# A change to a kernel

A Trainium2 kernel in raw Bass. Each change is traced through the code before it is run; then its result is given, and at the end why.

## The inputs

The reference program's inputs, by name, type and shape:

~~~text
r_dense_x: float32 [2048, 13]
r_lS_i: int32 [26, 2048]
L0_rec_lS_o: int32 [26, 4096]
L0_rec_emb_W: float32 [26, 12500, 128]
L0_rec_bot_w0: float32 [512, 13]
L0_rec_bot_b0: float32 [512]
L0_rec_bot_w1: float32 [256, 512]
L0_rec_bot_b1: float32 [256]
L0_rec_bot_w2: float32 [128, 256]
L0_rec_bot_b2: float32 [128]
L0_rec_top_w0: float32 [1024, 479]
L0_rec_top_b0: float32 [1024]
L0_rec_top_w1: float32 [1024, 1024]
L0_rec_top_b1: float32 [1024]
L0_rec_top_w2: float32 [1, 1024]
L0_rec_top_b2: float32 [1]
~~~

## The kernel

This version passes the check below.

~~~python
import concourse.bass as bass
from concourse import mybir
from contextlib import ExitStack
F32, F32R = mybir.dt.float32, mybir.dt.float32r
I32, U32 = mybir.dt.int32, mybir.dt.uint32
ACT, ALU = mybir.ActivationFunctionType, mybir.AluOpType
P = 128
BATCH, TABLES, ROWS, D = 2048, 26, 12500, 128
DENSE, BOT1, BOT2 = 13, 512, 256
TOP = 1024
TILE = 256
TILES = BATCH // TILE
HALVES = TILE // P
GROUPS = TILE // 4
PITCH = 32
FEATURES = TABLES + 1
DOT_ROWS = 3 * PITCH + FEATURES
M1, M2, MT = BOT1 // P, BOT2 // P, TOP // P
ROUND = 512
ROUNDS = BATCH // ROUND
WIDTH = [FEATURES - 1 - 2 * a for a in range(TABLES // 2)]
START = [sum(WIDTH[:a]) for a in range(TABLES // 2)]
HALF_PAIRS = sum(WIDTH)
PAIR_PITCH = 192
UNITS = [(4 * u, min(4, TABLES - 4 * u)) for u in range(7)]
NU = len(UNITS)
NT = BATCH // P
BY_ROW = TABLES - 1
FIRST_BY_ROW = 5
TILES_BY_ROW = (NT - FIRST_BY_ROW + 1) // 2
AT_ONCE = 32
COL_B1, COL_B2, COL_LAST = 0, M2, M2 + 1
COLUMNS = COL_LAST + 1
STAGED = 1024
SLOTS = 4
def bottom(r):
    layer0 = [("bottom0", 2 * r + 2, (r + 1) % 3), ("bottom0", 2 * r + 3, (r + 2) % 3)]
    if r == ROUNDS - 1:
        return [("bottom1", r, r % 3), ("turn", 6), ("bottom2", r, r % 3)]
    return [layer0[0], ("bottom1", r, r % 3), layer0[1], ("turn", 2 * r), ("split", 5 + r),
            ("half", r + 1, (r + 1) % 3), ("turn", 2 * r + 1), ("bottom2", r, r % 3)]
PROLOGUE = (
    [("split", 0), ("split", 1), ("split", 2), ("bottom0", 0, 2), ("bottom0", 1, 1), ("half", 0, 0),
     ("split", 3), ("zeros",), ("split", 4)]
    + bottom(0) + bottom(1) + bottom(2) + bottom(3)
    + [("x in vecs",), ("x",), ("split", 8)])
PHASE = [
    ("left", 5), ("dot", 0), ("dot", 1), ("dot", 2), ("turn", 0), ("dot", 3), ("left", 6),
    ("pairs", 0), ("pairs", 1), ("turn", 1), ("left", 7), ("flat",), ("x part",),
    ("flat part", 0), ("turn", 2), ("flat part", 1), ("x in vecs",), ("z turn", 0), ("turn", 3), ("z turn", 1),
    ("part", 0), ("part", 1), ("part", 2), ("turn", 4), ("x",), ("part", 3), ("part", 4), ("turn", 5), ("turn", 6)]
SPLITS_AFTER = {("dot", 0): 9, ("dot", 1): 10, ("dot", 2): 11, ("dot", 3): 12, ("pairs", 1): 13, ("flat",): 14,
                ("flat part", 0): 15, ("flat part", 1): 16}
FIRST = sum(([s, ("split", SPLITS_AFTER[s])] if s in SPLITS_AFTER else [s] for s in PHASE if s[0] != "left"), [])
LAST = ([s for s in PHASE if s[0] not in ("turn", "x in vecs", "x")]
        + [("part", 5), ("part", 6), ("part", 7)])
STEP = 4
LOOP_FROM = 4
LOOPED = (NT - LOOP_FROM) // STEP
def freed_by(steps, at):
    for kind, *n in reversed(steps[:at]):
        if kind in ("bottom0", "bottom1", "bottom2") and n[1] == steps[at][2]:
            return kind, n[0]
    return None
class Tile:
    def __init__(self, number, loop=None):
        self.number, self.loop = number, loop
    def count(self, each, plus):
        return self.both(STEP * each, each * self.number + plus)
    def both(self, each_loop, plus):
        return plus if self.loop is None else self.loop * each_loop + plus
    def turned(self, n, plus=0):
        return self.both(NU * STEP // 2, NU * (self.number // 2) + n // 2 + plus)
    @property
    def half(self):
        return self.number % 2
    @property
    def pair(self):
        return self.both(STEP // 2, self.number // 2)
def dlrm(nc, indices, tables, dense, bot_w0, bot_w1, bot_w2, top_w0, top_w1, columns, top_b1, top_w2, out):
    table_rows = tables.rearrange("t r d -> (t r) d")
    ctx = ExitStack()
    with ctx:
        def sb(name, shape, dt):
            return ctx.enter_context(nc.sbuf_tensor(name, shape, dt))
        def sem(name):
            return ctx.enter_context(nc.semaphore(name))
        staged = sb("staged", [P, SLOTS, STAGED], F32)
        z_rows = sb("z_rows", [P, 2, TOP // 2], F32)
        z0 = sb("z0", [P, 2, MT, P], F32R)
        w_top1_at = (nc.sbuf_base + 31) // 32 * 32
        sb("w_top1_region", [P, 2 * MT * TOP], F32)
        w_top1 = nc.alloc_sbuf_tensor_at("w_top1", [P, 2, MT, TOP], F32R, offset=w_top1_at)
        next_at = [w_top1_at]
        def early(name, shape, dt=F32R):
            at = next_at[0]
            words = 1
            for n in shape[1:]:
                words *= n
            next_at[0] += 4 * words
            return nc.alloc_sbuf_tensor_at(name, shape, dt, offset=at)
        w_bot0 = early("w_bot0", [96, BOT1])
        dense_hlh = early("dense_hlh", [96, BATCH])
        w_bot1 = early("w_bot1", [P, 2, M1, BOT2])
        w_bot2 = early("w_bot2", [P, 2, M2, D])
        h0 = early("h0", [P, 2, 2, M1, ROUND])
        h1 = early("h1", [P, 2, M2, ROUND])
        relu = early("relu", [P, 2, ROUND], F32)
        assert next_at[0] <= w_top1_at + 8 * MT * TOP
        ring = sb("ring", [P, TABLES, D], F32)
        vecs = sb("vecs", [P, GROUPS, 4, PITCH], F32)
        dots = sb("dots", [P, TABLES, PITCH], F32)
        spare = sb("spare", [P, 2, D], F32)
        row_list = sb("row_list", [1, TILES_BY_ROW * P], I32)
        row_lists = nc.dram_tensor("row_lists", (TILES_BY_ROW, P), I32, kind="Internal").ap()
        w_top0 = sb("w_top0", [P, 2, 4, TOP], F32R)
        x_all = sb("x_all", [P, BATCH], F32)
        x = sb("x", [P, 2, P], F32R)
        flat_a = sb("flat_a", [P, 2, 2, P], F32R)
        flat_b = sb("flat_b", [P, 2, P], F32R)
        pairs = sb("pairs", [P, 4, PAIR_PITCH], F32)
        wrapped = sb("wrapped", [P, TOP // 2], I32)
        weighed = sb("weighed", [P, 2, TOP // 2], F32)
        sums = sb("sums", [P, 2], F32)
        b1_rows = sb("b1_rows", [P, 2, TOP // 2], F32)
        w2_rows = sb("w2_rows", [P, 2, TOP // 2], F32)
        logits = sb("logits", [P, BATCH // P], F32)
        probs = sb("probs", [P, BATCH // P], F32)
        half_logit, probs_last = sb("half_logit", [P, 1], F32), sb("probs_last", [P, 1], F32)
        rows = sb("rows", [P, NT, TABLES], I32)
        cols = sb("cols", [P, COLUMNS], F32)
        ident = sb("ident", [P, P], F32)
        wrap = wrapped[:, :]
        base = weighed[:, :, :].bitcast(I32).rearrange("p a n -> p (a n)")
        turned = [ctx.enter_context(nc.psum_tensor(f"turned{n}", [P, 4, P], F32)) for n in range(2)]
        banks = [ctx.enter_context(nc.psum_tensor(f"banks{n}", [P, 2, 512], F32)) for n in range(3)]
        first_idx_in = sem("first_idx_in")
        idx_in, cols_in, rows_in = sem("idx_in"), sem("cols_in"), sem("rows_in")
        raw_in = [sem(f"raw_in{n}") for n in range(SLOTS)]
        high_made, low_made = sem("high_made"), sem("low_made")
        const_made = sem("const_made")
        zero_made = sem("zero_made")
        rows_step = sem("rows_step")
        gathered = [sem(f"gathered{u}") for u in range(NU)]
        turns = sem("turns")
        lists_out, list_in = sem("lists_out"), sem("list_in")
        rows_by_sp = [sem(f"rows_by_sp{n}") for n in range(2)]
        act_kept, dve_kept = sem("act_kept"), sem("dve_kept")
        x_kept = sem("x_kept")
        x_high, x_low = sem("x_high"), sem("x_low")
        bottom0_filled, h0_high, h0_low = sem("bottom0_filled"), sem("h0_high"), sem("h0_low")
        bottom1_filled, h1_high, h1_low = sem("bottom1_filled"), sem("h1_high"), sem("h1_low")
        relu_made = sem("relu_made")
        bottom2_filled, x_made = sem("bottom2_filled"), sem("x_made")
        dots_filled, dots_act, dots_dve = sem("dots_filled"), sem("dots_act"), sem("dots_dve")
        pairs_filled, pairs_act, pairs_dve = sem("pairs_filled"), sem("pairs_act"), sem("pairs_dve")
        flat_filled, flat_high, flat_low = sem("flat_filled"), sem("flat_high"), sem("flat_low")
        top0_filled, z_kept = sem("top0_filled"), sem("z_kept")
        zt_filled, zt_high, zt_low = sem("zt_filled"), sem("zt_high"), sem("zt_low")
        top1_filled, hidden_made, weighed_made = sem("top1_filled"), sem("hidden_made"), sem("weighed_made")
        half_logit_made, logit_made = sem("half_logit_made"), sem("logit_made")
        probs_made, last_probs_made, sent = sem("probs_made"), sem("last_probs_made"), sem("sent")
        RAW = ([("bot0", 0, 96, BOT1), ("dense", 0, 96, STAGED), ("bot1", 0, P, M1 * BOT2),
                ("bot2", 0, P, M2 * D), ("dense", 1, 96, STAGED)]
               + [("top0", k, P, TOP) for k in range(4)] + [("top1", k, P, TOP) for k in range(MT)])
        RAW_DMAS = [3 if nrows == 96 else 1 for _, _, nrows, _ in RAW]
        def raw_parts(n):
            kind, k, nrows, ncols = RAW[n]
            slot = staged[0:nrows, n % SLOTS, 0:ncols]
            if kind == "bot0":
                return slot, w_bot0[:, :], None
            if kind == "dense":
                return slot, dense_hlh[:, k * STAGED:(k + 1) * STAGED], None
            if kind in ("bot1", "bot2"):
                w = w_bot1 if kind == "bot1" else w_bot2
                return slot, *(w[:, s, :, :].rearrange("p k m -> p (k m)") for s in range(2))
            w = w_top0 if kind == "top0" else w_top1
            return slot, w[:, 0, k, :], w[:, 1, k, :]
        def raw_count(n):
            return 16 * sum(RAW_DMAS[n % SLOTS:n + 1:SLOTS])
        def vecs_out(tile, u):
            first, count = UNITS[u]
            groups = vecs[:, PITCH * tile.half:PITCH * tile.half + PITCH, :, 1 + first:1 + first + count]
            return groups.rearrange("p g q f -> p f q g")
        def turned_in(n, u):
            return turned[n % 2][:, 0:UNITS[u][1], :].rearrange("p f (q g) -> p f q g", q=4)
        def dots_in(src, q):
            groups = src[32 * q:32 * q + (32 if q < 3 else FEATURES), :, :].rearrange("i b (g c) -> i (b g) c", g=4)
            return groups[:, :, q * TABLES:(q + 1) * TABLES]
        def dots_out(n, q):
            return dots[32 * q:32 * q + (32 if q < 3 else FEATURES), :, 8 * n:8 * n + 8].rearrange("i j g -> i g j")
        def pairs_in(src, bank, a):
            block_ = src[0:2 * PITCH, bank, :].rearrange("p (a q i) -> p a q i", a=4, q=4)
            return block_[:, a % 4, :, 2 * a + 1:FEATURES]
        def pairs_out(a):
            return pairs[0:2 * PITCH, :, START[a]:START[a] + WIDTH[a]]
        def flat_a_in(src):
            return src[:, 0, 0:2 * P].rearrange("p (q e g) -> p e q g", q=4, e=2)
        def flat_a_out(s):
            return flat_a[:, s, :, :].rearrange("p e (q g) -> p e q g", q=4)
        def flat_b_in(src, e):
            return src[64:128, 1, 0:2 * P].rearrange("p (q e g) -> p e q g", q=4, e=2)[:, e]
        def flat_b_out(s, e):
            return by_q(flat_b[64 * e:64 * e + 64, s, :])
        def by_q(samples):
            return samples.rearrange("p (q g) -> p q g", q=4)
        def x_in_vecs(tile):
            return vecs[:, PITCH * tile.half:PITCH * tile.half + PITCH, :, 0].rearrange("p g q -> p q g")
        def x_of(tile):
            pair = x_all[:, bass.ds(tile.pair * TILE, TILE)]
            return pair.rearrange("p (q h g) -> p h q g", q=4, h=2)[:, tile.half]
        def zt_in(c):
            return A[:, c, :].rearrange("p (m s) -> p m s", m=4)
        def z0_of(c, s):
            return z0[:, s, 4 * c:4 * c + 4, :]
        def last_out(a, e):
            return out[64 * a + 32:64 * a + 64, 2 * (TILES - 1) + e:2 * (TILES - 1) + e + 1]
        def last_probs(a, e):
            return probs_last[64 * e + 32 * a:64 * e + 32 * a + 32, :]
        A, B, C = banks
        dot_banks = (A, B, A, B)
        pair_banks = (A, B)
        block = ctx.enter_context(nc.Block())
        @block.sync
        def _(sp):
            for arrived, halves in ((first_idx_in, slice(0, HALVES)), (idx_in, slice(HALVES, TILES * HALVES))):
                sp.dma_start(rows[:, halves, :], indices[:, halves, :]).then_inc(arrived, 16)
            for n, (kind, k, nrows, ncols) in enumerate(RAW):
                if n >= SLOTS:
                    sp.wait_ge(low_made, n - SLOTS + 1)
                if kind in ("bot0", "dense"):
                    src = bot_w0 if kind == "bot0" else dense[:, k * STAGED:(k + 1) * STAGED]
                    for c in range(3):
                        sp.dma_start(staged[32 * c:32 * c + 32, n % SLOTS, 0:ncols], src)\
                          .then_inc(raw_in[n % SLOTS], 16)
                else:
                    src = {"bot1": bot_w1, "bot2": bot_w2}.get(kind)
                    if src is None:
                        src = (top_w0 if kind == "top0" else top_w1)[:, k, :]
                    sp.dma_start(staged[:, n % SLOTS, 0:ncols], src).then_inc(raw_in[n % SLOTS], 16)
                if n == 0:
                    sp.dma_start(cols[:, :], columns).then_inc(cols_in, 16)
                if n == 8:
                    for row, values in ((b1_rows, top_b1), (w2_rows, top_w2)):
                        sp.dma_start(row[:, :, :].rearrange("p a n -> p (a n)"),
                                     values.to_broadcast([P, TOP])).then_inc(rows_in, 16)
            sp.wait_ge(rows_step, 8)
            sp.dma_start(row_lists.rearrange("t p -> p t"), rows[:, FIRST_BY_ROW::2, BY_ROW],
                         allow_slow_non_contiguous=True).then_inc(lists_out, 16)
            sp.wait_ge(lists_out, 16)
            sp.dma_start(row_list[:, :], row_lists.rearrange("(o t) p -> o (t p)", o=1)).then_inc(list_in, 16)
            sp.wait_ge(list_in, 16)
            numbers = [sp.alloc_register(f"row_number{n}") for n in range(AT_ONCE)]
            for t in range(TILES_BY_ROW):
                if t >= 2:
                    sp.wait_ge(turns, (FIRST_BY_ROW + 2 * (t - 2)) * NU + NU)
                for at in range(0, P, AT_ONCE):
                    sp.load(numbers, row_list[0:1, t * P + at:t * P + at + AT_ONCE])
                    for n, number in enumerate(numbers):
                        row = sp.snap(number, min_val=0, max_val=TABLES * ROWS - 1)
                        sp.dma_start(spare[at + n:at + n + 1, t % 2, :], table_rows[bass.ds(row, 1), :])\
                          .then_inc(rows_by_sp[t % 2], 16)
            sp.wait_ge(probs_made, 1)
            columns_ = 2 * (TILES - 1)
            sp.dma_start(out[:, 0:columns_], probs[:, 0:columns_]).then_inc(sent, 16)
            for a in range(2):
                some = slice(64 * a, 64 * a + 32)
                sp.dma_start(out[some, columns_:columns_ + 2], probs[some, columns_:columns_ + 2])                  .then_inc(sent, 16)
            sp.wait_ge(last_probs_made, 1)
            for a in range(2):
                sp.dma_start(last_out(a, 0), last_probs(a, 0), allow_slow_non_contiguous=True).then_inc(sent, 16)
            sp.wait_ge(sent, 16 * 7)
        @block.gpsimd
        def _(pool):
            nc.gpsimd.iota(base[:, 0:TILES * HALVES * TABLES], pattern=[[0, TILES * HALVES], [ROWS, TABLES]],
                           base=0, channel_multiplier=0).then_inc(const_made, 1)
            nc.gpsimd.memset(ident[:, :], 0.0).then_inc(const_made, 1)
            pool.wait_ge(const_made, 2)
            nc.gpsimd.affine_select(out=ident[:, :], in_=ident[:, :], compare_op=ALU.not_equal, fill=1.0,
                                    base=0, pattern=[[-1, P]], channel_multiplier=1)\
              .then_inc(const_made, 1)
            def gather_unit(k, u):
                first, count = UNITS[u]
                for f in range(first, first + count):
                    if f == BY_ROW and k in range(FIRST_BY_ROW, NT, 2):
                        continue
                    nc.gpsimd.indirect_dma_start(
                        out=ring[:, f, :], out_offset=None, in_=table_rows,
                        in_offset=bass.IndirectOffsetOnAxis(ap=rows[:, k, f:f + 1].bitcast(U32), axis=0))\
                      .then_inc(gathered[u], 16)
            pool.wait_ge(rows_step, 4)
            for k in range(NT):
                for u in range(NU):
                    if k == HALVES and u == 0:
                        pool.wait_ge(rows_step, 8)
                    if k > 0:
                        pool.wait_ge(turns, (k - 1) * NU + u + 1)
                    gather_unit(k, u)
        @block.scalar
        def _(act):
            act.wait_ge(cols_in, 16)
            nc.scalar.activation(probs[:, 0:1], cols[:, 0:1], ACT.Sigmoid)
            def split(n):
                slot, high, _ = raw_parts(n)
                act.wait_ge(raw_in[n % SLOTS], raw_count(n))
                nc.scalar.activation(high, slot, ACT.Copy).then_inc(high_made, 1)
            def turn(k, u):
                n = NU * k.half + u
                if n % 2 == 0:
                    act.wait_ge(turns, k.count(NU, u + 1))
                    nc.scalar.activation(vecs_out(k, u), turned_in(n, u), ACT.Copy).then_inc(act_kept, 1)
            def prologue():
                for kind, *n in PROLOGUE:
                    if kind == "split":
                        split(n[0])
                    elif kind == "turn":
                        turn(Tile(0), n[0])
                    elif kind == "x in vecs":
                        keep_x(Tile(0))
                    elif kind == "x":
                        take_x(Tile(0))
                    elif kind == "bottom0":
                        act.wait_ge(bottom0_filled, n[0] + 1)
                        m = n[0] % 2 * 2
                        nc.scalar.activation(h0[:, n[0] // 2 % 2, 0, m:m + 2, :], banks[n[1]][:, :, :], ACT.Relu)\
                          .then_inc(h0_high, 1)
                    elif kind == "bottom1":
                        act.wait_ge(bottom1_filled, n[0] + 1)
                        bias = cols[:, COL_B1:COL_B1 + 1]
                        nc.scalar.activation(relu[:, 0, :], banks[n[1]][:, 0, :], ACT.Relu, bias=bias)
                        nc.scalar.activation(h1[:, 0, 0, :], banks[n[1]][:, 0, :], ACT.Relu, bias=bias)\
                          .then_inc(h1_high, 1)
                    elif kind == "bottom2":
                        act.wait_ge(bottom2_filled, n[0] + 1)
                        nc.scalar.activation(x_all[:, n[0] * ROUND:(n[0] + 1) * ROUND], banks[n[1]][:, 0, :],
                                             ACT.Relu, bias=cols[:, COL_B2:COL_B2 + 1]).then_inc(x_made, 1)
            def keep_x(k):
                nc.scalar.activation(x_in_vecs(k), x_of(k), ACT.Copy).then_inc(x_kept, 1)
            def take_x(k):
                nc.scalar.activation(by_q(x[:, 0, :]), x_of(k), ACT.Copy).then_inc(x_high, 1)
            def phase(steps, k, i):
                for kind, *n in steps:
                    if kind == "split":
                        split(n[0])
                    elif kind == "turn":
                        turn(k, n[0])
                    elif kind == "x in vecs":
                        keep_x(k)
                    elif kind == "x":
                        take_x(k)
                    elif kind == "dot":
                        act.wait_ge(dots_filled, i.count(4, n[0] + 1))
                        for q in (0, 1):
                            last = nc.scalar.activation(dots_out(n[0], q), dots_in(dot_banks[n[0]], q), ACT.Copy)
                        last.then_inc(dots_act, 1)
                    elif kind == "pairs":
                        act.wait_ge(pairs_filled, i.count(2, n[0] + 1))
                        for a in ((0, 1, 2, 3), (8, 9, 10, 11))[n[0]]:
                            last = nc.scalar.activation(pairs_out(a), pairs_in(pair_banks[n[0]], 0, a), ACT.Copy)
                        last.then_inc(pairs_act, 1)
                    elif kind == "flat":
                        act.wait_ge(flat_filled, i.count(2, 1))
                        nc.scalar.activation(flat_a_out(0), flat_a_in(A), ACT.Copy).then_inc(flat_high, 1)
                        act.wait_ge(flat_filled, i.count(2, 2))
                        for e in range(2):
                            last = nc.scalar.activation(flat_b_out(0, e), flat_b_in(A, e), ACT.Copy)
                        last.then_inc(flat_high, 1)
                    elif kind == "flat part":
                        act.wait_ge(top0_filled, i.count(2, n[0] + 1))
                        nc.scalar.activation(z_rows[:, n[0], :], B[:, n[0], :], ACT.Relu).then_inc(z_kept, 1)
                    elif kind == "z turn":
                        act.wait_ge(zt_filled, i.count(2, n[0] + 1))
                        nc.scalar.activation(z0_of(n[0], 0), zt_in(n[0]), ACT.Copy).then_inc(zt_high, 1)
            prologue()
            phase(FIRST, Tile(1), Tile(0))
            for n in range(2, LOOP_FROM):
                phase(PHASE, Tile(n), Tile(n - 1))
            with act.Fori(0, LOOPED) as t:
                for n in range(LOOP_FROM, LOOP_FROM + STEP):
                    phase(PHASE, Tile(n, t), Tile(n - 1, t))
            phase(LAST, None, Tile(NT - 1))
            def send_probs(q, h, first, end):
                at = 64 * (q % 2) + 32 * h
                return nc.scalar.activation(
                    probs[at:at + 32, :].rearrange("p (t e) -> p t e", e=2)[:, first:end, q // 2],
                    logits[32 * q:32 * q + 32, :].rearrange("p (t h) -> p t h", h=2)[:, first:end, h],
                    ACT.Sigmoid, bias=cols[32 * q:32 * q + 32, COL_LAST:COL_LAST + 1])
            act.wait_ge(logit_made, NT - 1)
            for q in range(4):
                send_probs(q, 0, 0, TILES)
                last = send_probs(q, 1, 0, TILES - 1)
            last.then_inc(probs_made, 1)
            act.wait_ge(half_logit_made, 1)
            act.wait_ge(weighed_made, 2 * NT)
            nc.scalar.activation(probs_last[:, :], sums[:, 1:2], ACT.Sigmoid, bias=half_logit[:, :])\
              .then_inc(last_probs_made, 1)
            act.wait_ge(last_probs_made, 1)
            for a in range(2):
                nc.scalar.dma_start(last_out(a, 1), last_probs(a, 1), allow_slow_non_contiguous=True).then_inc(sent, 16)
        @block.vector
        def _(dve):
            def make_rows(lo, hi, steps):
                part = rows[:, lo:hi, :].rearrange("p h t -> p (h t)")
                count = (hi - lo) * TABLES
                nc.vector.tensor_scalar(wrap[:, 0:count], part, 0.0, float(ROWS), ALU.is_lt, ALU.mult)\
                  .then_inc(rows_step, 1)
                dve.wait_ge(rows_step, steps + 1)
                nc.vector.tensor_tensor(part, part, wrap[:, 0:count], ALU.add).then_inc(rows_step, 1)
                dve.wait_ge(rows_step, steps + 2)
                nc.vector.tensor_scalar(part, part, 0.0, float(ROWS - 1), ALU.max, ALU.min)\
                  .then_inc(rows_step, 1)
                dve.wait_ge(rows_step, steps + 3)
                nc.vector.tensor_tensor(part, part, base[:, lo * TABLES:hi * TABLES], ALU.add)\
                  .then_inc(rows_step, 1)
                dve.wait_ge(rows_step, steps + 4)
            dve.wait_ge(first_idx_in, 16)
            dve.wait_ge(const_made, 1)
            make_rows(0, HALVES, 0)
            def zeros():
                nc.vector.memset(vecs[:, :, :, FEATURES:PITCH], 0.0)
                nc.vector.memset(dots[96:128, :, :], 0.0)
                nc.vector.memset(pairs[2 * PITCH:P, :, :], 0.0)
                nc.vector.memset(pairs[0:2 * PITCH, :, HALF_PAIRS:HALF_PAIRS + 1], 1.0)
                nc.vector.memset(pairs[0:2 * PITCH, :, HALF_PAIRS + 1:PAIR_PITCH], 0.0).then_inc(zero_made, 1)
                dve.wait_ge(idx_in, 16)
                make_rows(HALVES, HALVES * TILES, 4)
            def split(n):
                slot, high, low = raw_parts(n)
                dve.wait_ge(high_made, n + 1)
                if RAW[n][0] == "bot0":
                    low, high, slot = high[64:96], high[64:96], slot[64:96]
                elif RAW[n][0] == "dense":
                    low, high, slot = high[32:64], high[32:64], slot[32:64]
                nc.vector.tensor_tensor(low, slot, high.bitcast(F32), ALU.subtract).then_inc(low_made, 1)
            def turn(k, u):
                n = NU * k.half + u
                if n % 2:
                    dve.wait_ge(turns, k.count(NU, u + 1))
                    nc.vector.tensor_copy(vecs_out(k, u), turned_in(n, u)).then_inc(dve_kept, 1)
            def take_x(k):
                dve.wait_ge(x_high, k.count(1, 1))
                nc.vector.tensor_tensor(by_q(x[:, 1, :]), x_of(k), by_q(x[:, 0, :].bitcast(F32)), ALU.subtract)\
                  .then_inc(x_low, 1)
            def weigh(c, i):
                dve.wait_ge(top1_filled, i.count(2, c + 1))
                nc.vector.tensor_tensor(C[:, c, :], C[:, c, :], b1_rows[:, c, :], ALU.add)\
                  .then_inc(hidden_made, 1)
                dve.wait_ge(hidden_made, i.count(2, c + 1))
                nc.vector.scalar_tensor_tensor(
                    weighed[:, c, :], C[:, c, :], 0.0, w2_rows[:, c, :],
                    ALU.max, ALU.mult, accum_out=sums[:, c:c + 1]).then_inc(weighed_made, 1)
            def logit(i, column):
                dve.wait_ge(weighed_made, i.count(2, 2))
                nc.vector.tensor_tensor(logits[:, bass.ds(column, 1)], sums[:, 0:1], sums[:, 1:2], ALU.add)\
                  .then_inc(logit_made, 1)
            def prologue():
                for kind, *n in PROLOGUE:
                    if kind == "split":
                        split(n[0])
                    elif kind == "turn":
                        turn(Tile(0), n[0])
                    elif kind == "zeros":
                        zeros()
                    elif kind == "x":
                        take_x(Tile(0))
                    elif kind == "bottom0":
                        dve.wait_ge(h0_high, n[0] + 1)
                        m = n[0] % 2 * 2
                        out0 = h0[:, n[0] // 2 % 2, :, m:m + 2, :]
                        nc.vector.scalar_tensor_tensor(out0[:, 1], banks[n[1]][:, :, :], 0.0, out0[:, 0].bitcast(F32),
                                                       ALU.max, ALU.subtract).then_inc(h0_low, 1)
                    elif kind == "bottom1":
                        dve.wait_ge(bottom1_filled, n[0] + 1)
                        bias = cols[:, COL_B1 + 1:COL_B1 + 2]
                        nc.vector.tensor_scalar(relu[:, 1, :], banks[n[1]][:, 1, :], bias, 0.0, ALU.add, ALU.max)
                        nc.vector.tensor_scalar(h1[:, 0, 1, :], banks[n[1]][:, 1, :], bias, 0.0, ALU.add, ALU.max)\
                          .then_inc(relu_made, 1)
                        dve.wait_ge(h1_high, n[0] + 1)
                        dve.wait_ge(relu_made, n[0] + 1)
                        nc.vector.tensor_tensor(h1[:, 1, :, :], relu[:, :, :], h1[:, 0, :, :].bitcast(F32),
                                                ALU.subtract).then_inc(h1_low, 1)
            def phase(steps, k, i, before, column):
                for kind, *n in steps:
                    if kind == "split":
                        split(n[0])
                    elif kind == "turn":
                        turn(k, n[0])
                    elif kind == "x":
                        take_x(k)
                    elif kind == "dot":
                        dve.wait_ge(dots_filled, i.count(4, n[0] + 1))
                        for q in (2, 3):
                            last = nc.vector.tensor_copy(dots_out(n[0], q), dots_in(dot_banks[n[0]], q))
                        last.then_inc(dots_dve, 1)
                    elif kind == "pairs":
                        dve.wait_ge(pairs_filled, i.count(2, n[0] + 1))
                        for a in ((4, 5, 6, 7), (12,))[n[0]]:
                            last = nc.vector.tensor_copy(pairs_out(a), pairs_in(pair_banks[n[0]], 1, a))
                        last.then_inc(pairs_dve, 1)
                    elif kind == "flat":
                        dve.wait_ge(flat_high, i.count(2, 1))
                        nc.vector.tensor_tensor(flat_a_out(1), flat_a_in(A), flat_a_out(0).bitcast(F32),
                                                ALU.subtract).then_inc(flat_low, 1)
                        dve.wait_ge(flat_high, i.count(2, 2))
                        for e in range(2):
                            last = nc.vector.tensor_tensor(flat_b_out(1, e), flat_b_in(A, e),
                                                           flat_b_out(0, e).bitcast(F32), ALU.subtract)
                        last.then_inc(flat_low, 1)
                    elif kind == "z turn":
                        dve.wait_ge(zt_high, i.count(2, n[0] + 1))
                        nc.vector.tensor_tensor(z0_of(n[0], 1), zt_in(n[0]), z0_of(n[0], 0).bitcast(F32),
                                                ALU.subtract).then_inc(zt_low, 1)
                    elif kind == "part" and n[0] == 3:
                        weigh(0, i)
                        if k is None:
                            dve.wait_ge(weighed_made, i.count(2, 1))
                            nc.vector.tensor_tensor(half_logit[:, :], sums[:, 0:1], cols[:, COL_LAST:COL_LAST + 1],
                                                    ALU.add).then_inc(half_logit_made, 1)
                    elif kind == "x part" and before is not None:
                        weigh(1, before)
                        logit(before, column)
                    elif kind == "part" and n[0] == 7:
                        weigh(1, i)
            prologue()
            dve.wait_ge(rows_in, 32)
            phase(FIRST, Tile(1), Tile(0), None, None)
            for n in range(2, LOOP_FROM):
                phase(PHASE, Tile(n), Tile(n - 1), Tile(n - 2), n - 2)
            with dve.Fori(0, LOOPED) as t:
                for n in range(LOOP_FROM, LOOP_FROM + STEP):
                    phase(PHASE, Tile(n, t), Tile(n - 1, t), Tile(n - 2, t), t * STEP + n - 2)
            phase(LAST, None, Tile(NT - 1), Tile(NT - 2), NT - 2)
        @block.tensor
        def _(pe):
            def split_product(dst, weights, values, first=True, last=True):
                terms = [(w, v) for (wh, wl), (vh, vl) in zip(weights, values)
                         for w, v in ((wh, vh), (wh, vl), (wl, vh))]
                for k, (w, v) in enumerate(terms):
                    ins = nc.tensor.matmul(dst, w, v, start=first and k == 0,
                                           stop=last and k == len(terms) - 1)
                return ins
            def turn(k, u):
                n = NU * k.half + u
                if not (k.loop is None and k.number == 0 and u < 2):
                    pe.wait_ge(dve_kept if n % 2 else act_kept, k.turned(n))
                first, count = UNITS[u]
                by_row = u == NU - 1 and k.half == 1 and k.number >= FIRST_BY_ROW
                if u < NU - 1:
                    pe.wait_ge(gathered[u], k.count(16 * count, 16 * count))
                else:
                    lacking = max(0, (k.number - FIRST_BY_ROW) // 2 + 1)
                    pe.wait_ge(gathered[u], k.both(16 * (STEP * count - STEP // 2),
                                                   16 * (count * (k.number + 1) - lacking)))
                if by_row:
                    pe.wait_ge(rows_by_sp[k.number // 2 % 2], k.both(16 * P, 16 * P))
                for c in range(count):
                    row_of = ring[:, first + c, :]
                    if by_row and first + c == BY_ROW:
                        row_of = spare[:, k.number // 2 % 2, :]
                    last = nc.tensor.transpose(turned[n % 2][:, c, :], row_of, ident[:, :])
                last.then_inc(turns, 1)
            def parts_of(w, k, cols_):
                return w[:, 0, k, cols_], w[:, 1, k, cols_]
            def chunk(m):
                return slice(m * P, m * P + P)
            everything = slice(0, ROUND)
            def bottom1_half(r, which, dst):
                some = range(which * (M1 // 2), (which + 1) * (M1 // 2))
                for m in range(M2):
                    last = split_product(dst[:, m, :], [parts_of(w_bot1, k, chunk(m)) for k in some],
                                         [parts_of(h0[:, r % 2], k, everything) for k in some],
                                         first=which == 0, last=which == 1)
                return last
            def wait_free(at):
                held = freed_by(PROLOGUE, at)
                if held is not None and held[0] == "bottom0":
                    pe.wait_ge(h0_high, held[1] + 1)
                    pe.wait_ge(h0_low, held[1] + 1)
                elif held is not None and held[0] == "bottom1":
                    pe.wait_ge(h1_high, held[1] + 1)
                    pe.wait_ge(h1_low, held[1] + 1)
                elif held is not None:
                    pe.wait_ge(x_made, held[1] + 1)
            def prologue():
                for at, (kind, *n) in enumerate(PROLOGUE):
                    if kind == "turn":
                        turn(Tile(0), n[0])
                    elif kind == "bottom0":
                        if n[0] in (0, 4):
                            pe.wait_ge(low_made, 2 if n[0] == 0 else 5)
                        wait_free(at)
                        start = n[0] // 2 * ROUND
                        for c in range(2):
                            last = nc.tensor.matmul(banks[n[1]][:, c, :], w_bot0[:, chunk(n[0] % 2 * 2 + c)],
                                                    dense_hlh[:, start:start + ROUND], start=True, stop=True)
                        last.then_inc(bottom0_filled, 1)
                    elif kind == "half":
                        if n[0] == 0:
                            pe.wait_ge(low_made, 3)
                        wait_free(at)
                        pe.wait_ge(h0_high, 2 * n[0] + 1)
                        pe.wait_ge(h0_low, 2 * n[0] + 1)
                        bottom1_half(n[0], 0, banks[n[1]])
                    elif kind == "bottom1":
                        pe.wait_ge(h0_high, 2 * n[0] + 2)
                        pe.wait_ge(h0_low, 2 * n[0] + 2)
                        bottom1_half(n[0], 1, banks[n[1]]).then_inc(bottom1_filled, 1)
                    elif kind == "bottom2":
                        if n[0] == 0:
                            pe.wait_ge(low_made, 4)
                        pe.wait_ge(h1_high, n[0] + 1)
                        pe.wait_ge(h1_low, n[0] + 1)
                        split_product(banks[n[1]][:, 0, :], [parts_of(w_bot2, k, chunk(0)) for k in range(M2)],
                                      [parts_of(h1, k, everything) for k in range(M2)]).then_inc(bottom2_filled, 1)
            def dot(i, n):
                for g in range(8):
                    group = vecs[:, PITCH * i.half + 8 * n + g, :, :]
                    last = nc.tensor.matmul(
                        dot_banks[n][0:DOT_ROWS, g // 4, g % 4 * P:g % 4 * P + 4 * TABLES],
                        group.rearrange("p q f -> p (q f)")[:, 0:DOT_ROWS], group[:, :, 0:TABLES],
                        start=True, stop=True)
                last.then_inc(dots_filled, 1)
            def turn_dots(n):
                for k, a in enumerate((range(8), range(8, 13))[n]):
                    both = 2 if k > 0 else 4
                    last = nc.tensor.transpose(
                        pair_banks[n][0:both * PITCH, k // 4, k % 4 * P:k % 4 * P + P],
                        dots[:, 2 * a:2 * a + both, :].rearrange("p e g -> p (e g)"), ident[:, :])
                last.then_inc(pairs_filled, 1)
            def flatten():
                for b, at in enumerate((0, PAIR_PITCH - P)):
                    for q in range(4):
                        wide = P if q == b == 0 else 2 * PITCH
                        last = nc.tensor.transpose(A[:, b, 2 * PITCH * q:2 * PITCH * q + wide],
                                                   pairs[0:wide, q, at:at + P], ident[0:wide, 0:wide])
                    last.then_inc(flat_filled, 1)
            def outputs(c):
                return slice(c * (TOP // 2), (c + 1) * (TOP // 2))
            def x_part():
                for c in range(2):
                    split_product(B[:, c, :], [(x[:, 0, :], x[:, 1, :])], [parts_of(w_top0, 0, outputs(c))],
                                  last=False)
            def flat_part(c, i):
                chunks = [flat_a[:, :, 0, :], flat_a[:, :, 1, :], flat_b]
                for k, values in enumerate(chunks):
                    for s in range(2):
                        nc.tensor.matmul(B[:, c, :], values[:, 0, :], w_top0[:, s, 1 + k, outputs(c)],
                                         start=False, stop=False)
                if c == 0:
                    pe.wait_ge(flat_low, i.count(2, 2))
                for k, values in enumerate(chunks):
                    last = nc.tensor.matmul(B[:, c, :], values[:, 1, :], w_top0[:, 0, 1 + k, outputs(c)],
                                            start=False, stop=k == 2)
                last.then_inc(top0_filled, 1)
            def turn_z(c):
                for m in range(4):
                    last = nc.tensor.transpose(A[:, c, chunk(m)], z_rows[:, c, chunk(m)], ident[:, :])
                last.then_inc(zt_filled, 1)
            halves_ = [[(k, 0, s) for k in some for s in range(2)] + [(k, 1, 0) for k in some]
                       for some in (range(0, MT // 2), range(MT // 2, MT))]
            products = halves_[0] + halves_[1]
            def top1_part(j):
                c, first = j // 4, j % 4 * 6
                for at in range(first, first + 6):
                    k, zs, ws = products[at]
                    last = nc.tensor.matmul(C[:, c, :], z0[:, zs, k, :], w_top1[:, ws, k, outputs(c)],
                                            start=at == 0, stop=at == len(products) - 1)
                if j % 4 == 3:
                    last.then_inc(top1_filled, 1)
            def phase(steps, k, i, first=False):
                for kind, *n in steps:
                    if kind == "turn":
                        turn(k, n[0])
                    elif kind == "left":
                        top1_part(n[0])
                    elif kind == "dot":
                        if n[0] == 0:
                            pe.wait_ge(act_kept, i.turned(0, NU if i.half else (NU + 1) // 2))
                            pe.wait_ge(dve_kept, i.turned(0, NU if i.half else NU // 2))
                            pe.wait_ge(x_kept, i.count(1, 1))
                            if first:
                                pe.wait_ge(zero_made, 1)
                            else:
                                pe.wait_ge(zt_high, i.count(2, 0))
                                pe.wait_ge(zt_low, i.count(2, 0))
                        elif n[0] == 1:
                            if not first:
                                pe.wait_ge(z_kept, i.count(2, 0))
                        else:
                            pe.wait_ge(dots_act, i.count(4, n[0] - 1))
                            pe.wait_ge(dots_dve, i.count(4, n[0] - 1))
                        dot(i, n[0])
                    elif kind == "pairs":
                        if n[0] == 0:
                            pe.wait_ge(dots_act, i.count(4, 4))
                            pe.wait_ge(dots_dve, i.count(4, 4))
                        pe.wait_ge(const_made, 3)
                        turn_dots(n[0])
                    elif kind == "flat":
                        pe.wait_ge(pairs_act, i.count(2, 2))
                        pe.wait_ge(pairs_dve, i.count(2, 2))
                        flatten()
                    elif kind == "x part":
                        pe.wait_ge(x_high, i.count(1, 1))
                        pe.wait_ge(x_low, i.count(1, 1))
                        if first:
                            pe.wait_ge(low_made, 9)
                        x_part()
                    elif kind == "flat part":
                        if n[0] == 0:
                            pe.wait_ge(flat_high, i.count(2, 2))
                        flat_part(n[0], i)
                    elif kind == "z turn":
                        pe.wait_ge(z_kept, i.count(2, n[0] + 1))
                        turn_z(n[0])
                    elif kind == "part":
                        if n[0] in (0, 2):
                            pe.wait_ge(zt_high, i.count(2, n[0] // 2 + 1))
                        if n[0] in (1, 3):
                            pe.wait_ge(zt_low, i.count(2, n[0] // 2 + 1))
                        if n[0] in (0, 4) and not first:
                            pe.wait_ge(weighed_made, i.count(2, n[0] // 4 - 1))
                        if n[0] == 0 and first:
                            pe.wait_ge(low_made, len(RAW))
                        top1_part(n[0])
            pe.wait_ge(const_made, 3)
            prologue()
            phase(FIRST, Tile(1), Tile(0), first=True)
            for n in range(2, LOOP_FROM):
                phase(PHASE, Tile(n), Tile(n - 1))
            with pe.Fori(0, LOOPED) as t:
                for n in range(LOOP_FROM, LOOP_FROM + STEP):
                    phase(PHASE, Tile(n, t), Tile(n - 1, t))
            phase(LAST, None, Tile(NT - 1))
def lay_out(inputs):
    import numpy as np
    def chunks(w):
        return np.ascontiguousarray(w.T.reshape(-1, P, w.shape[0]).transpose(1, 0, 2))
    a = {k.removeprefix("L0_rec_"): np.asarray(v) for k, v in inputs.items()}
    dense = np.zeros((PITCH, BATCH), np.float32)
    dense[0:DENSE] = a["r_dense_x"].T.reshape(DENSE, TILES, 2, 4, 32).transpose(0, 1, 3, 2, 4)\
        .reshape(DENSE, BATCH)
    dense[DENSE] = 1
    bot_w0 = np.zeros((PITCH, BOT1), np.float32)
    bot_w0[0:DENSE] = a["bot_w0"].T
    bot_w0[DENSE] = a["bot_b0"]
    w0 = a["top_w0"]
    top_w0 = np.zeros((P, 4, TOP), w0.dtype)
    top_w0[:, 0] = w0[:, 0:D].T
    for j in range(TABLES):
        for i in range(j + 1, FEATURES):
            r = START[j // 2] + i - (j // 2 * 2 + 1)
            column = w0[:, D + i * (i - 1) // 2 + j]
            if r < P:
                top_w0[r, 1 + j % 2] = column
            else:
                top_w0[r - P + 64 * (j % 2), 3] = column
    top_w0[HALF_PAIRS - P, 3] = a["top_b0"]
    columns = np.zeros((P, COLUMNS), np.float32)
    for at, v in ((COL_B1, a["bot_b1"]), (COL_B2, a["bot_b2"])):
        columns[:, at:at + v.size // P] = v.reshape(-1, P).T
    columns[:, COL_LAST] = a["top_b2"][0]
    return {
        "indices": np.ascontiguousarray(a["r_lS_i"].reshape(TABLES, -1, P).transpose(2, 1, 0)),
        "tables": np.ascontiguousarray(a["emb_W"]),
        "dense": dense,
        "bot_w0": bot_w0,
        "bot_w1": chunks(a["bot_w1"]),
        "bot_w2": chunks(a["bot_w2"]),
        "top_w0": top_w0,
        "top_w1": chunks(a["top_w1"]),
        "columns": columns,
        "top_b1": np.ascontiguousarray(a["top_b1"].reshape(1, TOP)),
        "top_w2": np.ascontiguousarray(a["top_w2"].reshape(1, TOP)),
    }
def kernel(**inputs):
    import concourse.bacc as bacc
    from concourse.bass_utils import run_bass_kernel_spmd
    nc = bacc.Bacc("TRN2", target_bir_lowering=False, num_devices=1)
    arrays = lay_out(inputs)
    args = [nc.dram_tensor(n, v.shape, mybir.dt.from_np(v.dtype), kind="ExternalInput").ap()
            for n, v in arrays.items()]
    out = nc.dram_tensor("out", (P, BATCH // P), F32, kind="ExternalOutput").ap()
    dlrm(nc, *args, out)
    r = run_bass_kernel_spmd(nc, [arrays], core_ids=[0])
    return r.results[0]["out"].reshape(2, 2, 32, TILES, 2).transpose(3, 1, 4, 0, 2).reshape(BATCH, 1)
~~~

## The check

Each version is built for the chip and then run in the instruction-level simulator with its race detector on. The run must end, and the outputs must be finite and agree with the reference within bounds. A version can fail by a data race, a semaphore race, a deadlock, NaN or inf, wrong values, a read of memory that it has not written, or a refusal by the build. The simulator fills memory that was never written with NaN and refuses most reads of bytes that still belong to an earlier tile.

## Change 1, to the kernel above

~~~diff
--- before.py
+++ after.py
@@ -26,13 +26,15 @@
 NU = len(UNITS)
 NT = BATCH // P
 BY_ROW = TABLES - 1
-FIRST_BY_ROW = 5
+FIRST_BY_ROW = 3
 TILES_BY_ROW = (NT - FIRST_BY_ROW + 1) // 2
 AT_ONCE = 32
+BETWEEN = 8
 COL_B1, COL_B2, COL_LAST = 0, M2, M2 + 1
 COLUMNS = COL_LAST + 1
 STAGED = 1024
 SLOTS = 4
+PIECE = 256
 def bottom(r):
     layer0 = [("bottom0", 2 * r + 2, (r + 1) % 3), ("bottom0", 2 * r + 3, (r + 2) % 3)]
     if r == ROUNDS - 1:
@@ -223,8 +225,17 @@
         block = ctx.enter_context(nc.Block())
         @block.sync
         def _(sp):
+            numbers = [sp.alloc_register(f"row_number{n}") for n in range(AT_ONCE)]
+            def fetch_rows(t, first, end):
+                place = (FIRST_BY_ROW // 2 + t) % 2
+                sp.load(numbers[0:end - first], row_list[0:1, t * P + first:t * P + end])
+                for p, number in zip(range(first, end), numbers):
+                    row = sp.snap(number, min_val=0, max_val=TABLES * ROWS - 1)
+                    sp.dma_start(spare[p:p + 1, place, :], table_rows[bass.ds(row, 1), :])\
+                      .then_inc(rows_by_sp[place], 16)
             for arrived, halves in ((first_idx_in, slice(0, HALVES)), (idx_in, slice(HALVES, TILES * HALVES))):
                 sp.dma_start(rows[:, halves, :], indices[:, halves, :]).then_inc(arrived, 16)
+            fetched = 0
             for n, (kind, k, nrows, ncols) in enumerate(RAW):
                 if n >= SLOTS:
                     sp.wait_ge(low_made, n - SLOTS + 1)
@@ -244,22 +255,22 @@
                     for row, values in ((b1_rows, top_b1), (w2_rows, top_w2)):
                         sp.dma_start(row[:, :, :].rearrange("p a n -> p (a n)"),
                                      values.to_broadcast([P, TOP])).then_inc(rows_in, 16)
-            sp.wait_ge(rows_step, 8)
-            sp.dma_start(row_lists.rearrange("t p -> p t"), rows[:, FIRST_BY_ROW::2, BY_ROW],
-                         allow_slow_non_contiguous=True).then_inc(lists_out, 16)
-            sp.wait_ge(lists_out, 16)
-            sp.dma_start(row_list[:, :], row_lists.rearrange("(o t) p -> o (t p)", o=1)).then_inc(list_in, 16)
-            sp.wait_ge(list_in, 16)
-            numbers = [sp.alloc_register(f"row_number{n}") for n in range(AT_ONCE)]
+                    sp.wait_ge(rows_step, 8)
+                    sp.dma_start(row_lists.rearrange("t p -> p t"), rows[:, FIRST_BY_ROW::2, BY_ROW],
+                                 allow_slow_non_contiguous=True).then_inc(lists_out, 16)
+                if n == 9:
+                    sp.wait_ge(lists_out, 16)
+                    sp.dma_start(row_list[:, :], row_lists.rearrange("(o t) p -> o (t p)", o=1)).then_inc(list_in, 16)
+                if n > 9:
+                    if n == 10:
+                        sp.wait_ge(list_in, 16)
+                    fetch_rows(0, fetched, fetched + BETWEEN)
+                    fetched += BETWEEN
             for t in range(TILES_BY_ROW):
                 if t >= 2:
                     sp.wait_ge(turns, (FIRST_BY_ROW + 2 * (t - 2)) * NU + NU)
-                for at in range(0, P, AT_ONCE):
-                    sp.load(numbers, row_list[0:1, t * P + at:t * P + at + AT_ONCE])
-                    for n, number in enumerate(numbers):
-                        row = sp.snap(number, min_val=0, max_val=TABLES * ROWS - 1)
-                        sp.dma_start(spare[at + n:at + n + 1, t % 2, :], table_rows[bass.ds(row, 1), :])\
-                          .then_inc(rows_by_sp[t % 2], 16)
+                for at in range(fetched if t == 0 else 0, P, AT_ONCE):
+                    fetch_rows(t, at, min(at + AT_ONCE, P))
             sp.wait_ge(probs_made, 1)
             columns_ = 2 * (TILES - 1)
             sp.dma_start(out[:, 0:columns_], probs[:, 0:columns_]).then_inc(sent, 16)
@@ -431,7 +442,10 @@
                     low, high, slot = high[64:96], high[64:96], slot[64:96]
                 elif RAW[n][0] == "dense":
                     low, high, slot = high[32:64], high[32:64], slot[32:64]
-                nc.vector.tensor_tensor(low, slot, high.bitcast(F32), ALU.subtract).then_inc(low_made, 1)
+                for at in range(0, RAW[n][3], PIECE):
+                    some = slice(at, at + PIECE)
+                    last = nc.vector.tensor_tensor(low[:, some], slot[:, some], high[:, some].bitcast(F32), ALU.subtract)
+                last.then_inc(low_made, 1)
             def turn(k, u):
                 n = NU * k.half + u
                 if n % 2:
@@ -477,8 +491,12 @@
                           .then_inc(relu_made, 1)
                         dve.wait_ge(h1_high, n[0] + 1)
                         dve.wait_ge(relu_made, n[0] + 1)
-                        nc.vector.tensor_tensor(h1[:, 1, :, :], relu[:, :, :], h1[:, 0, :, :].bitcast(F32),
-                                                ALU.subtract).then_inc(h1_low, 1)
+                        for m in range(M2):
+                            for at in range(0, ROUND, PIECE):
+                                some = slice(at, at + PIECE)
+                                last = nc.vector.tensor_tensor(h1[:, 1, m, some], relu[:, m, some],
+                                                               h1[:, 0, m, some].bitcast(F32), ALU.subtract)
+                        last.then_inc(h1_low, 1)
             def phase(steps, k, i, before, column):
                 for kind, *n in steps:
                     if kind == "split":
~~~

### Trace

1. The diff, hunk by hunk.
 - Constants: `FIRST_BY_ROW` 5 to 3, which also moves `TILES_BY_ROW`, `row_list`, `row_lists`, the gathers skipped on gpsimd, and `lacking` and `by_row` on the tensor engine. New names are `BETWEEN = 8` and `PIECE = 256`.
 - Sync, top: `fetch_rows` with `place = (FIRST_BY_ROW // 2 + t) % 2`; it touches `spare`, `rows_by_sp`, `row_list` and the registers.
 - Sync, RAW loop: the row list goes out at n == 8 and comes back at n == 9, and eight rows are fetched per entry for n > 9. The final loop fetches the remainder.
 - Vector `split`: the subtraction is cut into 256-column pieces, with one `low_made` increment.
 - Vector `bottom1`: the subtraction into `h1[:, 1]` is cut into four pieces, with one `h1_low` increment.

2. Sizes. TILES_BY_ROW = (16 - 3 + 1) // 2 = 7, for tiles 3, 5, 7, 9, 11, 13, 15. `rows[:, 3::2, BY_ROW]` has 7 columns and `row_lists` is (7, 128), so they match. `row_list` grows from 6 * 128 to 7 * 128 int32, which is 512 bytes per partition. The whole SBUF total was not asked for by so small a growth.

3. Can the sync queue deadlock on `sp.wait_ge(rows_step, 8)` at n == 8? Entry 8 already waits for `low_made` 5, the increment of split 4. In PROLOGUE, `("zeros",)` comes before split 4, and `zeros()` ends with `make_rows(HALVES, HALVES * TILES, 4)`, bringing `rows_step` to 8. That wait is therefore met before it is reached. `idx_in` is issued ahead of all RAW loads. No cycle.

4. List round trip. `lists_out` 16 is awaited at n == 9 before the DRAM read, and `list_in` 16 at n == 10 before the first `sp.load`. The skill's DMA page says that only the full completion count shows landed data, and both waits demand it. The rows column is final at `rows_step` 8 and nobody writes it afterwards.

5. Fetch ranges. RAW has 5 + 4 + 8 = 17 entries, so n = 10..16 gives seven calls: 0..8, 8..16, up to 48..56. Then `range(56, 128, 32)` gives 56..88, 88..120 and 120..128 by `min(at + AT_ONCE, P)`. All 128 partitions are written once, adding 128 * 16 = 2048. Later tiles use 0, 32, 64, 96. At most 32 registers are loaded. Do the fetches hold up the raw loads in a cycle? `fetch_rows` holds no wait, so no.

6. Gather counts on unit 6, count 2. Tile 2: lacking = (-1) // 2 + 1 = 0, wait 96, and 6 gathers were issued. Tile 3: lacking 1, wait 16 * (8 - 1) = 112, issued 7. Loop tile 4: lacking 1, wait 144, issued 9. Tile 5: lacking 2, wait 160, issued 10. Each loop trip adds 16 * (8 - 2) = 96, matching two skipped gathers in four tiles. These agree.

7. Places. The writer's `place` is (1 + t) % 2: tile 3 to 1, tile 5 to 0, tile 7 to 1, tile 9 to 0, tile 11 to 1, tile 13 to 0, tile 15 to 1. The reader's `spare[:, k.number // 2 % 2, :]`: number 3 to 1, number 5 to 0, number 7 to 1. Tiles 9, 11, 13 and 15 are numbers 5 and 7 on later trips. The places agree.

8. Do the reader's counts agree? The line is `pe.wait_ge(rows_by_sp[k.number // 2 % 2], k.both(16 * P, 16 * P))`, untouched by the diff.
 - Tile 3, static: `both` returns 2048 on place 1; the first fill brings 2048. Right.
 - Tile 5, loop 0: place 0, 0 + 2048; first fill of place 0. Right.
 - Tile 7, loop 0: place 1, 0 + 2048. This is the second fill of place 1, complete only at 4096. The wait is already satisfied by tile 3's fill.
 - Tile 9, loop 1: place 0, 4096, second fill. Right. Tile 13: 6144, third. Right.
 - Tile 11, loop 1: place 1, 4096, while its fill ends at 6144. Tile 15: 6144, while 8192 is needed.
 Before the change, tile 7 was the first user of place 1, so the formula fitted; tile 3 now adds one static fill there.

9. Is tile 7's read ordered by something else? Its fill is t = 2, issued on sync after `turns` reaches (3 + 0) * 7 + 7 = 28, the end of tile 3's turns. That protects tile 3's read from the overwrite. In the other direction, the transfers increment only `rows_by_sp[1]`. Its only waiters are these tensor waits, one short on place 1. The `gathered[6]` wait covers the gpsimd queue's transfers only, and the DMA page says that transfers are ordered by the completion semaphore alone. So `nc.tensor.transpose(turned[n % 2][:, c, :], row_of, ident[:, :])` of tile 7 unit 6 reads `spare[:, 1, :]` with no order against the 128 row writes. Timing may land them early, yet nothing requires it.

10. Consequence downstream. Fill t = 4 waits for turns 7 * 7 + 7 = 56, after tile 7's read, but t = 2's transfers may still be outstanding. The writes of t = 2 and t = 4 into one place are then also unordered, and tile 11's 4096 can be met by a mixture of increments. That is a semaphore race as well, but it comes after tile 7's read.

11. First fills against earlier readers. t = 0 and t = 1 have no wait, and use places 1 and 0, both fresh. Nothing else uses `spare`. t = 3 waits for 42, the end of tile 5, which frees place 0. Clean.

12. `split` pieces. Widths are 512, 1024, 1024, 256, 1024, then 1024 each, all multiples of 256. For bot0, `low` is `high[64:96]` written in place, each piece only over itself. All operands are in SBUF and shapes match. The increment sits on the last piece; the PSUM page calls the VectorE queue strict FIFO, and each piece is behind the same `high_made` wait.

13. `h1` pieces: m = 0, 1 and columns 0..256, 256..512 cover [P, 2, 512]. `relu_made` and `h1_high` waits still precede the first piece, and `h1_low` follows the last. The pieces neither overlap nor read each other's output.

14. Weighing. The retimed list, ranges, gather counts and subtraction pieces hold. The place 1 wait is one fill short for tiles 7, 11 and 15 on every schedule. The forecast is a data race on `spare[:, 1, :]`, first between the sync row DMAs for tile 7 and its transpose. Stale values would follow only if the timing is unlucky, and the semaphore mixture is met later.

Verdict before the run: it fails with a data race (chance of passing: 4 in 100).

### Result

The version was refused by the build.

~~~text
AssertionError: ran out of SBUF while allocating tensor ident (dt.float32[128, 128]); need 512B, have 240B (base=229104, top=229344)
  line 802, in kernel: dlrm(nc, *args, out)
  line 134, in dlrm: ident = sb("ident", [P, P], F32)
  line 87, in sb: return ctx.enter_context(nc.sbuf_tensor(name, shape, dt))
~~~

## Trying a fix

The build stops at `ident`: base=229104, top=229344 leave 240B for 512B, so 272B are lacking. Step 2 dismissed the cause: `FIRST_BY_ROW = 3` raises `TILES_BY_ROW` from 6 to 7, and `row_list` from 3072 to 3584 bytes per partition. The extra list must stay, so unused bytes have to make room. `wrapped` holds 512 words, but `make_rows` uses at most 14 * 26 = 364; nothing else reads it. Sizing it `(NT - HALVES) * TABLES` releases 592 bytes without sharing a buffer. Behind this refusal stands the fault of step 8: the `rows_by_sp` wait counts one fill too few for tiles 7, 11 and 15. The fill number within a place is `(k.number - FIRST_BY_ROW) // 4 + 1`, so the wait must use it.

~~~diff
--- before.py
+++ after.py
@@ -122,5 +122,5 @@
         flat_b = sb("flat_b", [P, 2, P], F32R)
         pairs = sb("pairs", [P, 4, PAIR_PITCH], F32)
-        wrapped = sb("wrapped", [P, TOP // 2], I32)
+        wrapped = sb("wrapped", [P, (NT - HALVES) * TABLES], I32)
         weighed = sb("weighed", [P, 2, TOP // 2], F32)
         sums = sb("sums", [P, 2], F32)
@@ -571,5 +571,6 @@
                                                    16 * (count * (k.number + 1) - lacking)))
                 if by_row:
-                    pe.wait_ge(rows_by_sp[k.number // 2 % 2], k.both(16 * P, 16 * P))
+                    fills = (k.number - FIRST_BY_ROW) // 4 + 1
+                    pe.wait_ge(rows_by_sp[k.number // 2 % 2], k.both(16 * P, 16 * P * fills))
                 for c in range(count):
                     row_of = ring[:, first + c, :]
~~~

The 592 released bytes exceed the missing 272, and `ident` is the last SBUF allocation. Both `make_rows` calls, of 52 and 364 columns, fit the smaller buffer. Tiles 3, 5 and 7 now wait for 2048, 2048 and 4096; tiles 11 and 15 for 6144 and 8192, each matching its fill. Later fills still wait for the earlier reader's turns, so no cycle appears. The remaining risk is an untested fault in the retimed sync queue or the subtraction pieces. Chance of passing: 86 in 100.

The patched version passed the check.

The pass confirms that the patched version builds, ends and meets the check, though it was not run on a chip. It cures the space fault: `wrapped` keeps every word that `make_rows` uses, and no overlap or part of the change is given up. About 320 bytes remain before padding. The wait's new count agrees with the recount of the fills, but no run tested that hunk alone.

## Why change 1 failed

The deciding rule is capacity: the Trainium skill's SBUF page gives 224 KiB per partition less a 16 KiB carveout. A one-partition tensor such as `row_list` still reserves its bytes on all 128 partitions. Before the change, a list of six tiles let the last tensor fit with less than 240 bytes to spare. For the second fault, the wait on a place's running count has to include every fill of that place up to and including the one it reads.

On a chip. The build refuses this version, so no program exists and nothing reaches a chip.

The trace in hindsight. Step 2 went wrong. It found the 512 bytes, then wrote "The whole SBUF total was not asked for by so small a growth", assuming room without adding anything up. The printed shapes show otherwise. The `sb()` tensors before `ident`, with `row_list` at 3584, sum to 212512 bytes; `ident` makes 213024. The limit is 224 - 16, about 208 KiB, or about 212,800, so the sum is already about 200 over before any padding. With the old list the total is 212512, only about 300 under.

Step 14 ranked the race first, though a refused build comes before any run. The short wait found in step 8 agrees with a recount as a real second fault, but no run showed it alone, because the patched version mends it together with the space. The recount of steps 5 to 7 agrees.

To carry over. When a changed constant feeds a tensor's shape in a kernel that nearly fills SBUF, add up every allocation in bytes per partition against the limit, counting a one-partition buffer at full cost, before following any race.
